# A change to a kernel

A Trainium2 kernel in Tile for eight cores. Each change is traced through the code before it is run; then its result is given, and at the end why.

## The inputs

From the reference program:

~~~python
kernel_name = 'mk_adj_resnorm_d2_adj_r2_eb3365'
~~~

The reference program's inputs, by name, type and shape, before any split over the cores:

~~~text
x: bfloat16 [3072, 128]
adj: bfloat16 [3072, 3072]
L0_gnn_w_h: bfloat16 [384, 128]
L0_gnn_w_hf: bfloat16 [256, 128]
L0_gnn_wq: bfloat16 [2, 128, 128]
L0_gnn_wk: bfloat16 [2, 128, 128]
L0_gnn_wv: bfloat16 [2, 128, 128]
L0_gnn_ffn_w: bfloat16 [2, 128, 128]
L0_gnn_ffn_b: bfloat16 [2, 128]
L1_gnn_W0: bfloat16 [3, 128, 128]
L1_gnn_b0: bfloat16 [128]
L1_gnn_W1: bfloat16 [3, 128, 128]
L1_gnn_b1: bfloat16 [128]
~~~

## The kernel

This version passes the check below.

~~~python
import concourse.bass as bass
from concourse import mybir
from concourse.masks import make_identity
BF = mybir.dt.bfloat16
F32 = mybir.dt.float32
ACT = mybir.ActivationFunctionType
ALU = mybir.AluOpType
R, T, P = 8, 3, 128
GROUPS = [list(range(8))]
ORDER = [(0, 0), (0, 1), (1, 0), (1, 1), (0, 2), (1, 2), (2, 0), (2, 1), (2, 2)]
ORDERED = {mybir.EngineType.PE, mybir.EngineType.Activation, mybir.EngineType.DVE, mybir.EngineType.Pool}
def input_shard_spec():
    return {"adj": (("core_a", "core_b", "hbm"), None)}
def kernel(tc, ins, outs):
    nc = tc.nc
    out = outs[0]
    with (
        tc.sbuf_pool(name="const", bufs=1) as cp,
        tc.sbuf_pool(name="work", bufs=2) as wp,
        tc.psum_pool(name="psum", bufs=2) as pp,
        tc.tile_pool(name="dram", bufs=1, space=bass.MemoryType.DRAM) as dp,
    ):
        Body(tc, nc, ins, out, cp, wp, pp, dp).run()
class Body:
    def __init__(self, tc, nc, ins, out, cp, wp, pp, dp):
        self.tc, self.nc, self.ins, self.out = tc, nc, ins, out
        self.cp, self.wp, self.pp, self.dp = cp, wp, pp, dp
    def c(self, shape, dt, name):
        return self.cp.tile(shape, dt, name=name, tag=name)
    def w(self, shape, dt, name, bufs=2):
        return self.wp.tile(shape, dt, name=name, tag=name, bufs=bufs)
    def bank(self, k, shape, dt, name):
        self.nps = getattr(self, "nps", 0) + 1
        return self.pp.tile(shape, dt, name=f"{name}_{self.nps}", tag=f"ps{self.nps}", bufs=1, offset=2048 * k)
    def big(self, shape, dt, name):
        self.kb = (getattr(self, "kb", -1) + 1) % len(self.slots)
        return self.bank(2 * self.slots[self.kb], shape, dt, name)
    def rot(self, shape, dt, name):
        self.kr = (getattr(self, "kr", -1) + 1) % len(self.rots)
        return self.bank(self.rots[self.kr], shape, dt, name)
    def att_ps(self, shape, dt, name):
        return self.bank(6, shape, dt, name)
    def misc(self, shape, dt, name="misc"):
        self.kmm = (getattr(self, "kmm", -1) + 1) % len(self.miscs)
        return self.bank(self.miscs[self.kmm], shape, dt, name)
    def m1(self, shape, dt, name):
        if self.late:
            self.km = 13 - getattr(self, "km", 6)
            return self.bank(self.km, shape, dt, name)
        return self.misc(shape, dt, name)
    def warm(self, n, rhs, lhs=None):
        ps = self.att_ps([P, 512], F32, "warm")
        for _ in range(n):
            self.nc.tensor.matmul(ps[:, :rhs.shape[-1]], rhs[:, :P] if lhs is None else lhs, rhs, start=True, stop=True)
    def load(self):
        nc, ins = self.nc, self.ins
        self.A = [self.c([P, 3072], BF, f"A{c}") for c in range(T)]
        adj = ins["adj"][:, :].rearrange("(p t) j -> p t j", t=T)
        self.xall = self.c([P, R, T, P], BF, "xall")
        x = ins["x"][:, :].rearrange("(r p t) f -> p r (t f)", r=R, t=T)
        xv = self.xall[:].rearrange("p r t f -> p r (t f)")
        sy, ac = nc.sync, nc.scalar
        for h, q in enumerate((sy, ac)):
            q.dma_start(out=xv[:, h * 4:(h + 1) * 4], in_=x[:, h * 4:(h + 1) * 4])
        self.wh = self.c([P, 3, P], BF, "wh")
        ac.dma_start(out=self.wh[:], in_=ins["L0_gnn_w_h"][:, :].rearrange("(i p) f -> p i f", p=P))
        self.whf = self.c([P, 2, P], BF, "whf")
        ac.dma_start(out=self.whf[:], in_=ins["L0_gnn_w_hf"][:, :].rearrange("(i p) f -> p i f", p=P))
        for h in range(2):
            sy.dma_start(out=self.A[0][:, h * 1536:(h + 1) * 1536], in_=adj[:, 0, h * 1536:(h + 1) * 1536])
        self.nat = {}
        sy.dma_start(out=self.A[1][:], in_=adj[:, 1, :])
        for n in ("wk", "wv", "wq", "ffn_w"):
            self.nat[n] = self.c([P, 2, P], BF, "nat_" + n)
            if n == "ffn_w":
                sy.dma_start(out=self.A[2][:], in_=adj[:, 2, :])
            sy.dma_start(out=self.nat[n][:], in_=ins["L0_gnn_" + n][:, :, :].rearrange("b o f -> o b f"))
        self.fb = self.c([1, 2, P], BF, "fb")
        sy.dma_start(out=self.fb[:], in_=ins["L0_gnn_ffn_b"][:, :].rearrange("(o b) f -> o b f", o=1))
        self.W = {}
        for l in range(2):
            self.W[l] = self.c([P, 3, P], BF, f"W{l}")
            sy.dma_start(out=self.W[l][:], in_=ins[f"L1_gnn_W{l}"][:, :, :].rearrange("k f o -> f k o"))
        self.bb = self.c([1, P], BF, "bb")
        sy.dma_start(out=self.bb[:], in_=ins["L1_gnn_b0"][:].rearrange("(o f) -> o f", o=1))
        sy.dma_start(out=self.b1[0:1, :], in_=ins["L1_gnn_b1"][:].rearrange("(o f) -> o f", o=1))
    def consts(self):
        nc = self.nc
        self.idb = self.c([P, P], BF, "idb")
        self.idf = self.c([P, P], F32, "idf")
        make_identity(nc, self.idb[:])
        make_identity(nc, self.idf[:])
        self.wz = self.c([P, P], BF, "wz")
        nc.vector.memset(self.wz[:], 0.5)
        self.mhalf = self.c([P, 1], F32, "mhalf")
        nc.vector.memset(self.mhalf[:], -0.5)
        self.mone = self.c([P, 1], F32, "mone")
        nc.vector.memset(self.mone[:], -1.0)
        self.ones = self.c([2, P], BF, "ones")
        nc.vector.memset(self.ones[:], 1.0)
        iot = self.c([P, 24], mybir.dt.int32, "iot")
        nc.gpsimd.iota(iot[:], pattern=[[1, 24]], base=0, channel_multiplier=0)
        self.iota = self.c([P, 24], F32, "iota")
        nc.gpsimd.tensor_copy(self.iota[:], iot[:])
        self.off = self.c([P, 3, 8], F32, "off")
        for t in range(T):
            nc.gpsimd.memset(self.off[:, t, :], float(t * R * P))
        warm = self.c([P, 1], F32, "warmt")
        nc.scalar.activation(warm[:], self.mhalf[:], ACT.Tanh)
        self.warm(26, self.wz[:])
        pid = nc.scalar.partition_id()
        self.xl = self.c([P, T * P], BF, "xl")
        nc.scalar.copy(
            self.xl[:], self.xall[:].rearrange("p r t f -> p r (t f)")[:, bass.ds(pid, 1), :].rearrange("p o f -> p (o f)")
        )
    def setup(self):
        nc = self.nc
        V, S, PE = nc.vector, nc.scalar, nc.tensor
        G = self.att_ps([P, 512], F32, "G")
        for i in range(24):
            s = self.xall[:, i // 3, i % 3, :]
            PE.matmul(G[:, :P], s, s, start=(i == 0), stop=(i == 23))
        Gf = self.c([P, P], F32, "Gf")
        V.tensor_copy(Gf[:], G[:, :P])
        ps = self.rot([P, 3, P], BF, "xlps")
        for c in range(T):
            PE.transpose(ps[:, c, :], self.xl[:, c * P:(c + 1) * P], self.idb[:])
        xlT = self.c([P, 3, P], BF, "xlT")
        xlTf = self.c([P, 3, P], F32, "xlTf")
        S.copy(xlTf[:], ps[:])
        self.adj_quarter(0, 0)
        self.adj_quarter(0, 1)
        gx = self.rot([P, T * P], F32, "Gx")
        for c in range(T):
            PE.matmul(gx[:, c * P:(c + 1) * P], xlTf[:, c, :], Gf[:], start=True, stop=True)
        cn2 = self.c([P, T], F32, "cn2")
        rcn = self.c([P, T], F32, "rcn")
        for c in range(T):
            junk = self.w([P, P], F32, "junk")
            V.tensor_tensor_reduce(junk[:], gx[:, c * P:(c + 1) * P], self.xl[:, c * P:(c + 1) * P], 1.0, 0.0, ALU.mult, ALU.add, cn2[:, c:c + 1])
        nc.gpsimd.tensor_tensor(rcn[:], cn2[:], self.mhalf[:].to_broadcast([P, T]), ALU.pow)
        self.adj_quarter(0, 2)
        self.adj_quarter(0, 3)
        wps = self.rot([P, 4, P], BF, "wtps")
        for i, src in enumerate((self.whf[:, 0, :], self.whf[:, 1, :], self.wh[:, 1, :], self.wh[:, 2, :])):
            PE.transpose(wps[:, i, :], src, self.idb[:])
        wt = self.c([P, 4, P], BF, "wt")
        V.tensor_copy(wt[:], wps[:])
        S.copy(xlT[:], ps[:])
        self.xlT, self.wt = xlT, wt
        self.gxs = self.c([P, T, P], F32, "gxs")
        for c in range(T):
            S.mul(self.gxs[:, c, :], gx[:, c * P:(c + 1) * P], rcn[:, c:c + 1])
    def attw(self, b):
        nc, V = self.nc, self.nc.vector
        ps = self.rot([P, 3, P], BF, f"wt_{b}")
        for i, n in enumerate(("wk", "wv", "wq")):
            nc.tensor.transpose(ps[:, i, :], self.nat[n][:, b, :], self.idb[:])
        wqd = self.c([P, 2, 2, 64], BF, f"wqd{b}")
        wkd = self.c([P, 2, 2, 64], BF, f"wkd{b}")
        wv = self.c([P, P], BF, f"wv{b}")
        hd = [ps[:, i, :].rearrange("p (h d) -> p h d", h=2) for i in (0, 2)]
        for d in range(2):
            V.tensor_copy(wkd[:, :, d, :], hd[0])
        V.tensor_copy(wv[:], ps[:, 1, :])
        for d in range(2):
            V.tensor_copy(wqd[:, :, d, :], hd[1])
        self.wqd.append(wqd)
        self.wkd.append(wkd)
        self.wv.append(wv)
    def ffw(self):
        ps = self.rot([P, 2, P], BF, "ffps")
        for b in range(2):
            self.nc.tensor.transpose(ps[:, b, :], self.nat["ffn_w"][:, b, :], self.idb[:])
        ff = self.c([P, 2, P], F32, "ff")
        self.nc.vector.tensor_copy(ff[:], ps[:])
        self.ffT = [ff[:, b, :] for b in range(2)]
        yield
        ps = self.rot([P, 2], F32, "bbps")
        self.nc.tensor.matmul(ps[:, 0:1], self.bb[:], self.ones[0:1, 0:1], start=True, stop=True)
        self.nc.tensor.matmul(ps[:, 1:2], self.fb[:, 0, :], self.ones[0:1, 0:1], start=True, stop=True)
        self.b0T = self.c([P, 1], F32, "b0T")
        self.nc.vector.tensor_copy(self.b0T[:], ps[:, 0:1])
        self.nfb = self.c([P, 1], F32, "nfb")
        self.nc.vector.tensor_scalar(self.nfb[:], ps[:, 1:2], -1.0, None, ALU.mult)
        yield
        ps = self.rot([P, P], F32, "fbps")
        self.nc.tensor.matmul(ps[:], self.ones[0:1, :], self.fb[:, 1, :], start=True, stop=True)
        self.fbb = self.c([P, P], F32, "fbb")
        self.nfbb = self.c([P, P], F32, "nfbb")
        self.nc.vector.tensor_copy(self.fbb[:], ps[:])
        self.nc.vector.tensor_scalar(self.nfbb[:], ps[:], -1.0, None, ALU.mult)
        yield
    def adj_quarter(self, c, u):
        nc = self.nc
        A = self.A[c][:].rearrange("q (r p t) -> q r t p", r=R, t=T)
        if u == 0:
            self.adjT.append(self.c([P, R, T, P], BF, f"adjT{c}"))
        ps = self.rot([P, 2 * T, P], BF, "adjps")
        for i in range(2):
            for t in range(T):
                nc.tensor.transpose(ps[:, i * T + t, :], A[:, u * 2 + i, t, :], self.idb[:])
        dst = self.adjT[c][:, u * 2:u * 2 + 2, :, :].rearrange("p r t n -> p (r t) n")
        (nc.vector.tensor_copy if u % 2 else nc.scalar.copy)(dst, ps[:])
    def y_part(self, c):
        nc, PE = self.nc, self.nc.tensor
        Y = self.rot([P, P], F32, "Yps")
        for i in range(24):
            if c == 0 and i == 12:
                Wps = self.rot([P, 2 * P], F32, "Wps")
                PE.matmul(Wps[:], self.wh[:, 0, :], self.wt[:, 0:2, :].rearrange("p a b -> p (a b)"), start=True, stop=True)
                self.Wf = self.c([P, 2 * P], F32, "Wf")
                nc.vector.tensor_copy(self.Wf[:], Wps[:])
            PE.matmul(Y[:], self.xall[:, i // T, i % T, :], self.adjT[c][:, i // T, i % T, :], start=(i == 0), stop=False)
        PE.matmul(Y[:], self.gxs[:, c, :], self.idf[:], start=False, stop=True)
        Yf = self.w([P, P], F32, "Yf")
        nc.vector.tensor_copy(Yf[:], Y[:])
        self.Yf[c] = Yf
    def f_part(self, c):
        nc, PE, V = self.nc, self.nc.tensor, self.nc.vector
        f0 = self.rot([P, P], F32, "f0")[:]
        PE.matmul(f0, self.wt[:, 2, :], self.xlT[:, c, :], start=True, stop=False)
        PE.matmul(f0, self.Wf[:, :P], self.Yf[c][:], start=False, stop=True)
        r0 = self.w([P, P], F32, "r0")
        V.tensor_scalar(r0[:], f0, 0.0, None, ALU.max)
        f12 = self.rot([P, 2, P], F32, "f12")
        f1, f2 = f12[:, 0, :], f12[:, 1, :]
        PE.matmul(f2, self.wt[:, 3, :], self.xlT[:, c, :], start=True, stop=True)
        PE.matmul(f1, self.Wf[:, P:], self.Yf[c][:], start=True, stop=True)
        t1 = self.w([P, P], F32, "t1")
        V.tensor_tensor(t1[:], r0[:], f1, ALU.mult)
        xh = self.w([P, P], BF, "xTh", bufs=3)
        V.tensor_tensor(xh[:], t1[:], f2, ALU.add)
        xT = self.c([P, P], F32, f"x0_{c}")
        V.tensor_tensor(xT[:], t1[:], f2, ALU.add)
        self.xT[c], self.xh[c] = xT, xh
    def send(self, dst, src, sem, pat):
        self.nsend += 1
        self.cc.remote_dma_broadcast_einops(dst, src, remote_sem=sem, repeat=pat, local_sem=self.s_loc)
        self.sent.append(src)
    def prepare(self, b, c):
        nc, V = self.nc, self.nc.vector
        xh = self.xh[c]
        kk = self.misc([P, 3 * P], F32, "kk")
        for h in range(2):
            nc.tensor.matmul(kk[:, h * P:(h + 1) * P], self.wkd[b][:, h, :, :].rearrange("p a d -> p (a d)"), xh[:], start=True, stop=True)
        nc.tensor.matmul(kk[:, 2 * P:], xh[:], self.wv[b][:], start=True, stop=True)
        kv = self.c([P, 3 * P], BF, f"kv{b}{c}")
        V.tensor_copy(kv[:], kk[:])
        self.send(self.KV[b][c][:], kv[:, :2 * P], self.s_kv[b][c], "R p f -> S p R f")
        self.cc.wait_inc(self.s_kv[b][c], 16, acquire=[self.KV[b][c][:]])
        self.send(self.VV[b][c][:], kv[:, 2 * P:], self.s_vv[b][c], "R p f -> S p R f")
        self.cc.wait_inc(self.s_vv[b][c], 16, acquire=[self.VV[b][c][:]])
        xlo = self.w([P, P], BF, "xTl")
        V.tensor_tensor(xlo[:], self.xT[c][:], xh[:], ALU.subtract)
        yield
        qps = self.misc([P, 2 * P], F32, "qps")
        for h in range(2):
            w = self.wqd[b][:, h, :, :].rearrange("p a d -> p (a d)")
            nc.tensor.matmul(qps[:, h * P:(h + 1) * P], w, xh[:], start=True, stop=False)
            nc.tensor.matmul(qps[:, h * P:(h + 1) * P], w, xlo[:], start=False, stop=True)
        QQ = self.c([P, 2 * P], BF, f"QQ{b}{c}")
        V.tensor_copy(QQ[:], qps[:])
        V.tensor_tensor(QQ[64:, :], qps[64:, :], QQ[64:, :], ALU.subtract)
        self.QQ[b, c] = QQ
        yield
    def epilogue(self, b, c, att):
        nc, V = self.nc, self.nc.vector
        af = self.w([P, P], F32, "af")
        V.tensor_copy(af[:], att)
        if b == 0:
            xpb = self.w([P, P], F32, "xpb")
            V.tensor_scalar(xpb[:], self.xT[c][:], self.nfb[:], None, ALU.subtract)
        yield
        ps = self.m1([P, P], F32, "aT")
        nc.tensor.transpose(ps[:], af[:], self.idf[:])
        aT = self.w([P, P], F32, "aTs")
        V.tensor_copy(aT[:], ps[:])
        yield
        z = self.m1([P, P], F32, "z")
        if b == 0:
            nc.tensor.matmul(z[:], self.ffT[b], aT[:], start=True, stop=True)
            xh = self.w([P, P], BF, "xTh", bufs=3)
            V.scalar_tensor_tensor(xh[:], z[:], self.nfb[:], xpb[:], ALU.max, ALU.add)
            xT = self.c([P, P], F32, f"x1_{c}")
            V.scalar_tensor_tensor(xT[:], z[:], self.nfb[:], xpb[:], ALU.max, ALU.add)
            self.xT[c], self.xh[c] = xT, xh
            yield
            yield from self.prepare(1, c)
            xp = self.m1([P, P], F32, "xn1ps")
            nc.tensor.transpose(xp[:], xT[:], self.idf[:])
            xn = self.c([P, P], F32, f"xn1_{c}")
            V.tensor_tensor(xn[:], xp[:], self.fbb[:], ALU.add)
            self.xN[c] = xn
            yield 1
        else:
            nc.tensor.matmul(z[:], aT[:], self.ffT[b], start=True, stop=True)
            x = self.c([P, P], F32, f"x2_{c}")
            zm = self.w([P, P], F32, "zm")
            V.tensor_tensor(zm[:], z[:], self.nfbb[:], ALU.max)
            V.tensor_tensor(x[:], zm[:], self.xN[c][:], ALU.add)
            junk = self.w([P, P], F32, "junk")
            fl2 = self.w([P, 1], F32, "fl2")
            V.tensor_tensor_reduce(junk[:], x[:], x[:], 1.0, 1e-6 * P, ALU.mult, ALU.add, fl2[:])
            rfl = self.w([P, 1], F32, "rfl")
            nc.gpsimd.tensor_tensor(rfl[:], fl2[:], self.mhalf[:], ALU.pow)
            xb = self.c([P, P], BF, f"xb{c}")
            nc.gpsimd.tensor_copy(xb[:], x[:])
            yield
            xn = self.w([P, P], F32, "xn")
            V.tensor_scalar(xn[:], x[:], rfl[:], None, ALU.mult)
            yield
            ps = self.m1([P, P], F32, "xnT")
            nc.tensor.transpose(ps[:], xn[:], self.idf[:])
            xs = self.c([P, 2 * P], BF, f"xns{c}")
            V.tensor_copy(xs[:, :P], ps[:])
            V.tensor_tensor(xs[:, P:], ps[:], xs[:, :P], ALU.subtract)
            self.xns[c] = xs
            self.send(self.XN[c][:], xs[:], self.s_xn[c], "R p f -> S p R f")
            self.cc.wait_inc(self.s_xn[c], 16, acquire=[self.XN[c][:]])
            self.send(self.XD[c * R * P:(c + 1) * R * P, :].rearrange("(r p) f -> r p f", r=R), xb[:], self.s_xd, "R p f -> S R p f")
            if c == T - 1:
                self.cc.wait_inc(self.s_xd, 48, acquire=[self.XD[:, :]])
            yield
    def step(self, n=1):
        for _ in range(n):
            for g in list(self.side):
                if next(g, StopIteration) is StopIteration:
                    self.side.remove(g)
    def score(self, un):
        nc = self.nc
        b, c, t, u = un
        sc = self.big([P, 4, 2, P], F32, "sc")
        for i in range(4):
            for h in range(2):
                nc.tensor.matmul(sc[:, i, h, :], self.KV[b][t][:, u * 4 + i, h * P:(h + 1) * P], self.QQ[b, c][:, h * P:(h + 1) * P], start=True, stop=True)
        S = self.w([P, 4, 2, P], BF, "S", bufs=4)
        nc.scalar.activation(S[:], sc[:], ACT.Tanh)
        return S
    def av(self, un, S):
        nc = self.nc
        b, c, t, u = un
        if (b, c) not in self.att:
            self.att[b, c] = self.bank(6 - (b + c) % 2, [P, P], F32, "att")
            self.seen[b, c] = 0
        att = self.att[b, c]
        for i in range(4):
            for h in range(2):
                k = self.seen[b, c]
                self.seen[b, c] += 1
                nc.tensor.matmul(
                    att[:, h * 64:(h + 1) * 64], S[:, i, h, :],
                    self.VV[b][t][:, u * 4 + i, h * 64:(h + 1) * 64],
                    start=(k == 0), stop=(k == 47), skip_group_check=True,
                )
        if self.seen[b, c] == 48:
            self.side.append(self.epilogue(b, c, att[:]))
    def unit(self, side=True):
        un = self.units.pop(0)
        self.pend.append((un, self.score(un)))
        if len(self.pend) > 2:
            self.av(*self.pend.pop(0))
        if side:
            self.step()
    def fill(self, n, data):
        ps = self.bank(3, [P, 512], F32, "fill")
        for _ in range(n):
            self.nc.tensor.matmul(ps[:], self.idb[:], data[:, :512], start=True, stop=True)
    def attention(self):
        while self.units:
            self.unit()
        while self.pend:
            self.av(*self.pend.pop(0))
            self.step()
    def cos(self):
        nc, V = self.nc, self.nc.vector
        self.late = True
        self.miscs, self.slots = [7], [0, 1, 2]
        self.cand = [self.c([P, T, 8], F32, f"cand{c}") for c in range(T)]
        self.ci = [self.c([P, T, 8], mybir.dt.uint32, f"ci{c}") for c in range(T)]
        self.Zt = [self.c([P, T], F32, f"Zt{c}") for c in range(T)]
        self.kb = -1
        exs = [self.c([P, 1024], BF, f"ex{i}") for i in range(2)]
        def mm(i, ps, u):
            c, t = ORDER[i]
            hi = self.XN[t][:, u * 4:(u + 1) * 4, 0:P]
            lo = self.XN[t][:, u * 4:(u + 1) * 4, P:]
            lh, ll = self.xns[c][:, :P], self.xns[c][:, P:]
            nc.tensor.matmul(ps[:, u, :], lh, hi, start=True, stop=False)
            nc.tensor.matmul(ps[:, u, :], lh, lo, start=False, stop=False)
            nc.tensor.matmul(ps[:, u, :], ll, hi, start=False, stop=True)
        def vmax(i, ps):
            c, t = ORDER[i]
            V.max(self.cand[c][:, t, :], ps[:].rearrange("p a b -> p (a b)"))
        def soft(i, ps):
            c, t = ORDER[i]
            nm = self.w([P, 1], F32, "nm")
            nc.scalar.mul(nm[:], self.cand[c][:, t, 0:1], -1.0)
            nc.scalar.activation(exs[i % 2][:], ps[:].rearrange("p a b -> p (a b)"), ACT.Exp, bias=nm[:], scale=1.0, accum_out=self.Zt[c][:, t:t + 1])
        def index(i, ps):
            c, t = ORDER[i]
            V.max_index(self.ci[c][:, t, :], self.cand[c][:, t, :], ps[:].rearrange("p a b -> p (a b)"))
        n = len(ORDER)
        ps = [None] * n
        def scan(i):
            ps[i] = self.big([P, 2, 512], F32, "cosps")
            mm(i, ps[i], 0)
            if i == 0:
                self.step()
            mm(i, ps[i], 1)
            if i == 0:
                vmax(i, ps[i])
                self.step()
            else:
                vmax(i, ps[i])
            if i < n - 1:
                soft(i, ps[i])
        def to(g, mark):
            while next(g) != mark:
                pass
        def zipped(gs, mark):
            gs = list(gs)
            while gs:
                for g in list(gs):
                    if next(g) == mark:
                        gs.remove(g)
        scan(0)
        top = {c: self.top3(c) for c in range(T)}
        for i in range(1, n):
            while ORDER[i][0] not in self.xns:
                self.step()
            scan(i)
            if i <= 2:
                self.step()
            if i == 7:
                zipped((top[0], top[1]), "B")
            index(i - 1, ps[i - 1])
            if i == 6:
                zipped((top[0], top[1]), "A")
        while self.side:
            self.step()
        zipped((top[0], top[1]), "C")
        index(n - 1, ps[n - 1])
        to(top[2], "A")
        soft(n - 1, ps[n - 1])
        to(top[2], "B")
        to(top[2], "C")
        zipped((top[0], top[1]), "D")
        self.fill(14, exs[1])
        zipped((top[0], top[1]), "E")
        to(top[2], "D")
        zipped((top[0], top[1]), "F")
        self.fill(6, exs[1])
        to(top[2], "E")
        to(top[2], "F")
    def top3(self, c):
        nc, V = self.nc, self.nc.vector
        cand, Zt = self.cand[c], self.Zt[c]
        cf = cand[:].rearrange("p t e -> p (t e)")
        ids = self.w([P, 24], F32, "ids")
        v8 = self.w([P, 8], F32, "v8")
        V.max(v8[:], cf)
        yield
        V.tensor_tensor(ids[:], self.ci[c][:].rearrange("p t e -> p (t e)"), self.off[:].rearrange("p t e -> p (t e)"), ALU.add)
        yield
        nv = self.w([P, 1], F32, "nv")
        nc.scalar.mul(nv[:], v8[:, 0:1], -1.0)
        wt = self.w([P, T], F32, "wtz")
        nc.scalar.activation(wt[:], cand[:, :, 0], ACT.Exp, bias=nv[:], scale=1.0)
        e3 = self.w([P, 3], F32, "e3")
        nc.scalar.activation(e3[:], v8[:, 0:3], ACT.Exp, bias=nv[:], scale=1.0)
        pos = self.w([P, 8], mybir.dt.uint32, "pos")
        V.max_index(pos[:], v8[:], cf)
        yield
        posf = self.w([P, 3], F32, "posf")
        V.tensor_copy(posf[:], pos[:, 0:3])
        yield
        idxf = self.w([P, 3], F32, "idxf")
        for k in range(3):
            junk = self.w([P, 24], F32, "junk24")
            V.scalar_tensor_tensor(junk[:], self.iota[:], posf[:, k:k + 1], ids[:], ALU.is_equal, ALU.mult, accum_out=idxf[:, k:k + 1])
            yield
        idx = self.w([P, 3], mybir.dt.uint32, "idx")
        V.tensor_copy(idx[:], idxf[:])
        yield
        nb = []
        for k in range(3):
            g = self.w([P, P], BF, f"nb{k}", bufs=3)
            nc.gpsimd.indirect_dma_start(
                out=g[:], out_offset=None, in_=self.XD[:, :],
                in_offset=bass.IndirectOffsetOnAxis(ap=idx[:, k:k + 1], axis=0),
            )
            nb.append(g)
        yield "A"
        Z = self.w([P, 1], F32, "Z")
        jz = self.w([P, T], F32, "jz")
        V.tensor_tensor_reduce(jz[:], wt[:], Zt[:], 1.0, 0.0, ALU.mult, ALU.add, Z[:])
        yield
        rz = self.w([P, 1], F32, "rz")
        V.reciprocal(rz[:], Z[:])
        yield
        nrz = self.w([P, 1], F32, "nrz")
        nc.scalar.mul(nrz[:], rz[:], -1.0)
        cw = self.w([P, 3], F32, "cw")
        cs = self.w([P, 1], F32, "cs")
        nc.scalar.activation(cw[:], e3[:], ACT.Exp, bias=nrz[:], scale=rz[:], accum_out=cs[:])
        yield "B"
        rc = self.w([P, 1], F32, "rc")
        V.reciprocal(rc[:], cs[:])
        yield
        cwn = self.w([P, 3], F32, "cwn")
        V.tensor_scalar(cwn[:], cw[:], rc[:], None, ALU.mult)
        yield
        dg = self.w([P, 3, P], BF, "dg", bufs=3)
        for k in range(3):
            nc.scalar.mul(dg[:, k, :], self.idb[:], cwn[:, k:k + 1])
        yield "C"
        y = self.bank((6, 7, 0)[c], [P, P], F32, "yps")
        nc.tensor.matmul(y[:], self.idb[:], self.xl[:, c * P:(c + 1) * P], start=True, stop=False)
        for k in range(3):
            nc.tensor.matmul(y[:], dg[:, k, :], nb[k][:], start=False, stop=(k == 2))
        mv, rs = yield from self.stats(y)
        yield "D"
        xb = self.w([P, P], BF, "xcb")
        V.tensor_scalar(xb[:], y[:], mv[:, 0:1], rs[:], ALU.subtract, ALU.mult)
        yield
        x1 = self.c([P, P], F32, f"xr_{c}")
        V.tensor_scalar(x1[:], y[:], mv[:, 0:1], rs[:], ALU.subtract, ALU.mult)
        yield
        self.x1[c] = x1
        ps = self.bank((1, 2, 3)[c], [P, P], BF, "xcT")
        nc.tensor.transpose(ps[:], xb[:], self.idb[:])
        xT = self.c([P, P], BF, f"xcT0{c}")
        nc.scalar.copy(xT[:], ps[:])
        yield "E"
        self.conv_in(0, c, xT)
        yield "F"
    def stats(self, y):
        nc, V = self.nc, self.nc.vector
        st = self.w([P, 6], F32, "st")
        V.bn_stats(st[:], y[:])
        yield
        mv = self.w([P, 2], F32, "mv", bufs=3)
        V.bn_aggr(mv[:], st[:])
        yield
        rs = self.w([P, 1], F32, "rs", bufs=3)
        ve = self.w([P, 1], F32, "ve")
        V.tensor_scalar(ve[:], mv[:, 1:2], 1e-5, None, ALU.add)
        nc.gpsimd.tensor_tensor(rs[:], ve[:], self.mhalf[:], ALU.pow)
        yield
        return mv, rs
    def conv_in(self, l, c, xT):
        nc = self.nc
        self.xcT[l][c] = xT
        up = self.bank((6, 7, 6)[c] if l else (4, 5, 4)[c], [P, P], F32, "ups")
        nc.tensor.matmul(up[:], xT[:], self.W2x[l][:], start=True, stop=True)
        u = self.c([P, P], BF, f"u{l}{c}")
        nc.scalar.copy(u[:], up[:])
        self.send(self.U[l][c][:], u[:], self.s_u[l][c], "R p f -> S p R f")
        self.cc.wait_inc(self.s_u[l][c], 16, acquire=[self.U[l][c][:]])
    def accs(self, base):
        return [dict(ps=self.bank(base + c, [P, P], F32, "acc"), n=0) for c in range(T)]
    def mm(self, a, l, r, last):
        self.nc.tensor.matmul(a["ps"][:], l, r, start=(a["n"] == 0), stop=last)
        a["n"] += 1
    def extra(self, a, pairs):
        for l, r in pairs:
            self.mm(a, l, r, False)
    def parts(self, acc, src, transposed, *order):
        for c, t in order:
            for r in range(R):
                a, s = self.adjT[c][:, r, t, :], src[t][:, r, :]
                l, m = (s, a) if transposed else (a, s)
                self.mm(acc[c], l, m, t == T - 1 and r == R - 1)
    def l1(self):
        nc, V = self.nc, self.nc.vector
        W, U, Y = self.W, self.U, self.Y
        x0, x1 = self.xcT
        def fin_y(l, c, acc):
            y = self.c([P, P], BF, f"yy{l}{c}")
            nc.scalar.copy(y[:], acc[c]["ps"][:])
            self.send(Y[l][c][:], y[:], self.s_y[l][c], "R p f -> S p R f")
            self.cc.wait_inc(self.s_y[l][c], 16, acquire=[Y[l][c][:]])
        def elu(c, acc):
            a = acc[c]["ps"][:]
            e = self.w([P, P], F32, "elu", bufs=3)
            nc.scalar.activation(e[:], a, ACT.Exp, bias=self.b0T[:], scale=1.0)
            e2 = self.w([P, P], F32, "elu2", bufs=3)
            V.tensor_scalar(e2[:], e[:], 1.0, -1.0, ALU.min, ALU.add)
            hT = self.c([P, P], BF, f"xcT1{c}")
            V.scalar_tensor_tensor(hT[:], a, self.b0T[:], e2[:], ALU.add, ALU.max)
            return hT
        def out(c, acc):
            a = acc[c]["ps"][:]
            e = self.w([P, P], F32, "elu", bufs=3)
            nc.scalar.activation(e[:], a, ACT.Exp, bias=self.mone[:], scale=1.0)
            yield
            h = self.w([P, P], F32, "hh", bufs=3)
            V.scalar_tensor_tensor(h[:], e[:], 1.0, a, ALU.min, ALU.max)
            yield
            y = self.w([P, P], F32, "yo", bufs=3)
            V.tensor_tensor(y[:], h[:], self.x1[c][:], ALU.add)
            yield
            st = self.w([P, 6], F32, "st3", bufs=3)
            V.bn_stats(st[:], y[:])
            yield
            mv = self.w([P, 2], F32, "mv3", bufs=3)
            V.bn_aggr(mv[:], st[:])
            yield
            ve = self.w([P, 1], F32, "ve3", bufs=3)
            V.tensor_scalar(ve[:], mv[:, 1:2], 1e-5, None, ALU.add)
            rs = self.w([P, 1], F32, "rs3", bufs=3)
            nc.gpsimd.tensor_tensor(rs[:], ve[:], self.mhalf[:], ALU.pow)
            yield
            o = self.c([P, P], BF, f"o{c}")
            V.tensor_scalar(o[:], y[:], mv[:, 0:1], rs[:], ALU.subtract, ALU.mult)
            self.send(self.O[:, :, c, :], o[:], self.s_o[c], "R p f -> S p R f")
            self.cc.wait_inc(self.s_o[c], 16, acquire=[self.O[:, :, c, :]])
            yield
        A = self.accs(0)
        self.parts(A, U[0], False, (0, 0), (1, 0), (0, 1), (1, 1))
        for c in (0, 1):
            self.extra(A[c], [(x0[c][:], W[0][:, 1, :])])
        self.parts(A, U[0], False, (0, 2))
        fin_y(0, 0, A)
        self.parts(A, U[0], False, (1, 2))
        fin_y(0, 1, A)
        self.parts(A, U[0], False, (2, 0), (2, 1))
        self.extra(A[2], [(x0[2][:], W[0][:, 1, :])])
        self.parts(A, U[0], False, (2, 2))
        fin_y(0, 2, A)
        B = self.accs(3)
        for c in range(T):
            self.extra(B[c], [(self.W02[0][:], x0[c][:])])
        self.parts(B, Y[0], True, (0, 0), (1, 0), (0, 1), (1, 1), (0, 2))
        h0 = elu(0, B)
        self.parts(B, Y[0], True, (1, 2))
        h1 = elu(1, B)
        self.parts(B, Y[0], True, (2, 0))
        self.conv_in(1, 0, h0)
        self.parts(B, Y[0], True, (2, 1))
        self.conv_in(1, 1, h1)
        self.parts(B, Y[0], True, (2, 2))
        h2 = elu(2, B)
        C = self.accs(0)
        for c in range(2):
            self.extra(C[c], [(x1[c][:], W[1][:, 1, :])])
        self.conv_in(1, 2, h2)
        self.parts(C, U[1], False, (0, 0), (1, 0), (0, 1), (1, 1), (0, 2))
        fin_y(1, 0, C)
        self.parts(C, U[1], False, (1, 2))
        fin_y(1, 1, C)
        self.extra(C[2], [(x1[2][:], W[1][:, 1, :])])
        self.parts(C, U[1], False, (2, 0), (2, 1), (2, 2))
        fin_y(1, 2, C)
        D = self.accs(3)
        for c in range(T):
            self.extra(D[c], [
                (x1[c][:], self.W02[1][:]), (self.ones[:], self.b1[:]),
            ])
        self.parts(D, Y[1], False, (0, 0), (1, 0), (0, 1), (1, 1), (0, 2))
        g = [out(c, D) for c in range(T)]
        next(g[0])
        self.parts(D, Y[1], False, (1, 2))
        next(g[1])
        self.parts(D, Y[1], False, (2, 0), (2, 1), (2, 2))
        for _ in range(5):
            next(g[0])
            next(g[1])
        for i in (2, 2, 0, 2, 1):
            next(g[i])
        ov = self.out[:, :].rearrange("(r p t) f -> p r t f", r=R, t=T)
        nc.sync.dma_start(out=ov[:, :, 0, :], in_=self.O[:, :, 0, :])
        for _ in g[2]:
            pass
        nc.sync.dma_start(out=ov[:, :, 1:3, :], in_=self.O[:, :, 1:3, :])
    def run(self):
        nc, tc = self.nc, self.tc
        self.xT, self.xh, self.xN, self.QQ, self.xns, self.x1 = {}, {}, {}, {}, {}, {}
        self.fy, self.Yf, self.att, self.side = {}, {}, {}, []
        self.xcT = [{}, {}]
        self.seen = {}
        self.late = False
        self.miscs = [7, 6]
        self.slots, self.rots = [0, 1], [0, 1, 2, 3, 4, 5]
        self.units = [(b, c, t, u) for b in range(2) for c, t in ORDER for u in range(2)]
        self.pend = []
        self.KV = [[self.c([P, R, 2 * P], BF, f"KV{b}{t}") for t in range(T)] for b in range(2)]
        self.VV = [[self.c([P, R, P], BF, f"VV{b}{t}") for t in range(T)] for b in range(2)]
        self.XN = [self.c([P, R, 2 * P], BF, f"XN{t}") for t in range(T)]
        self.XD = self.dp.tile([T * R * P, P], BF, name="XD")
        self.U = [[self.c([P, R, P], BF, f"U{l}{t}") for t in range(T)] for l in range(2)]
        self.Y = [[self.c([P, R, P], BF, f"Y{l}{t}") for t in range(T)] for l in range(2)]
        self.O = self.c([P, R, T, P], BF, "O")
        bufs = [x[:] for b in (*self.KV, *self.VV) for x in b] + [x[:] for x in self.XN] + [self.XD[:, :]]
        bufs += [x[:] for g in (*self.U, *self.Y) for x in g] + [self.O[:]]
        self.b1 = self.c([2, P], BF, "b1")
        nc.vector.memset(self.b1[:], 1.0)
        self.load()
        with tc.manual_schedule(engines=ORDERED):
            self.consts()
            with tc.collective(replica_groups=GROUPS, shared_outs=bufs, sems=32) as cc:
                self.cc = cc
                s = iter(cc.sems)
                self.s_kv = [[next(s) for _ in range(T)] for _ in range(2)]
                self.s_vv = [[next(s) for _ in range(T)] for _ in range(2)]
                self.s_xn = [next(s) for _ in range(T)]
                self.s_xd = next(s)
                self.s_u = [[next(s) for _ in range(T)] for _ in range(2)]
                self.s_y = [[next(s) for _ in range(T)] for _ in range(2)]
                self.s_o = [next(s) for _ in range(T)]
                self.s_loc = next(s)
                self.nsend, self.sent = 0, []
                self.body()
                cc.wait_inc(
                    self.s_loc, self.nsend * nc.gpsimd.remote_dma_broadcast_local_sem_inc,
                    acquire_for_writing=self.sent, block_collective=True,
                )
    def body(self):
        nc = self.nc
        self.adjT, self.wqd, self.wkd, self.wv = [], [], [], []
        self.setup()
        p = [self.prepare(0, c) for c in range(T)]
        self.y_part(0)
        self.attw(0)
        self.adj_quarter(1, 0)
        self.f_part(0)
        self.adj_quarter(1, 1)
        self.adj_quarter(1, 2)
        next(p[0])
        self.adj_quarter(1, 3)
        self.y_part(1)
        self.adj_quarter(2, 0)
        self.f_part(1)
        next(p[0])
        self.adj_quarter(2, 1)
        self.adj_quarter(2, 2)
        next(p[1])
        self.adj_quarter(2, 3)
        self.y_part(2)
        self.rots = [4, 5]
        self.unit(False)
        self.f_part(2)
        self.unit(False)
        next(p[1])
        next(p[2])
        self.miscs = [7]
        self.unit(False)
        self.unit(False)
        self.unit(False)
        self.rots = [4]
        self.attw(1)
        ff = self.ffw()
        for g in (ff, ff, ff, p[2]):
            self.unit(False)
            next(g)
        self.miscs = [4, 7]
        self.W02, self.W2x = [], []
        for l in range(2):
            n = self.c([P, P], BF, f"W02{l}")
            nc.gpsimd.tensor_tensor(n[:], self.W[l][:, 0, :], self.W[l][:, 2, :], ALU.subtract)
            self.W02.append(n)
            n = self.c([P, P], BF, f"W2x{l}")
            nc.gpsimd.tensor_scalar(n[:], self.W[l][:, 2, :], 2.0, None, ALU.mult)
            self.W2x.append(n)
        self.attention()
        self.rots = [4, 5]
        self.cos()
        self.l1()
~~~

## The check

Each version is built for the chip and then run in the instruction-level simulator with its race detector on. The run must end, and the outputs must be finite and agree with the reference within bounds. A version can fail by a data race, a semaphore race, a deadlock, NaN or inf, wrong values, a read of memory that it has not written, or a refusal by the build. The simulator fills memory that was never written with NaN and refuses most reads of bytes that still belong to an earlier tile. Tile gives a tile its slot at its first write; tiles of one tag take their slots in the order in which the code first writes them, while other ready work may be reordered; a deadlock over slots is found when the kernel is built.

## Change 1, to the kernel above

~~~diff
--- before.py
+++ after.py
@@ -139,6 +139,7 @@
             junk = self.w([P, P], F32, "junk")
             V.tensor_tensor_reduce(junk[:], gx[:, c * P:(c + 1) * P], self.xl[:, c * P:(c + 1) * P], 1.0, 0.0, ALU.mult, ALU.add, cn2[:, c:c + 1])
         nc.gpsimd.tensor_tensor(rcn[:], cn2[:], self.mhalf[:].to_broadcast([P, T]), ALU.pow)
+        S.copy(xlT[:], ps[:])
         self.adj_quarter(0, 2)
         self.adj_quarter(0, 3)
         wps = self.rot([P, 4, P], BF, "wtps")
@@ -146,7 +147,6 @@
             PE.transpose(wps[:, i, :], src, self.idb[:])
         wt = self.c([P, 4, P], BF, "wt")
         V.tensor_copy(wt[:], wps[:])
-        S.copy(xlT[:], ps[:])
         self.xlT, self.wt = xlT, wt
         self.gxs = self.c([P, T, P], F32, "gxs")
         for c in range(T):
@@ -201,11 +201,13 @@
             for t in range(T):
                 nc.tensor.transpose(ps[:, i * T + t, :], A[:, u * 2 + i, t, :], self.idb[:])
         dst = self.adjT[c][:, u * 2:u * 2 + 2, :, :].rearrange("p r t n -> p (r t) n")
-        (nc.vector.tensor_copy if u % 2 else nc.scalar.copy)(dst, ps[:])
-    def y_part(self, c):
+        (nc.vector.tensor_copy if u % 2 and (c, u) != (2, 3) else nc.scalar.copy)(dst, ps[:])
+    def y_part(self, c, hook=None):
         nc, PE = self.nc, self.nc.tensor
         Y = self.rot([P, P], F32, "Yps")
         for i in range(24):
+            if i == 12 and hook:
+                hook()
             if c == 0 and i == 12:
                 Wps = self.rot([P, 2 * P], F32, "Wps")
                 PE.matmul(Wps[:], self.wh[:, 0, :], self.wt[:, 0:2, :].rearrange("p a b -> p (a b)"), start=True, stop=True)
@@ -341,7 +343,7 @@
         nc = self.nc
         b, c, t, u = un
         if (b, c) not in self.att:
-            self.att[b, c] = self.bank(6 - (b + c) % 2, [P, P], F32, "att")
+            self.att[b, c] = self.bank(5 + (b + c) % 2, [P, P], F32, "att")
             self.seen[b, c] = 0
         att = self.att[b, c]
         for i in range(4):
@@ -722,9 +724,9 @@
         self.setup()
         p = [self.prepare(0, c) for c in range(T)]
         self.y_part(0)
-        self.attw(0)
         self.adj_quarter(1, 0)
         self.f_part(0)
+        self.attw(0)
         self.adj_quarter(1, 1)
         self.adj_quarter(1, 2)
         next(p[0])
@@ -737,18 +739,17 @@
         self.adj_quarter(2, 2)
         next(p[1])
         self.adj_quarter(2, 3)
-        self.y_part(2)
         self.rots = [4, 5]
         self.unit(False)
+        self.y_part(2, lambda: self.unit(False))
+        self.unit(False)
         self.f_part(2)
+        self.rots = [4]
+        next(p[1])
         self.unit(False)
-        next(p[1])
+        self.miscs = [7]
         next(p[2])
-        self.miscs = [7]
         self.unit(False)
-        self.unit(False)
-        self.unit(False)
-        self.rots = [4]
         self.attw(1)
         ff = self.ffw()
         for g in (ff, ff, ff, p[2]):
~~~

### Trace

1. Hunks in order.
 - `setup`: `S.copy(xlT[:], ps[:])` moves up, before `adj_quarter(0, 2)`; it reads tile `xlps`.
 - `adj_quarter`: quarter (2,3) is evacuated by ACT instead of DVE.
 - `y_part`: gains `hook`, called at i == 12.
 - `score`/`av`: the `att` bank changes from `6 - (b + c) % 2` to `5 + (b + c) % 2`.
 - `body`, first: `attw(0)` moves after `f_part(0)`, which shifts the `rot` counter.
 - `body`, second: `rots = [4, 5]` and one unit come before `y_part(2)`, a unit runs inside it, a third precedes `f_part(2)`, and `rots = [4]` and `miscs = [7]` move.

2. The `xlT` copy. Does the source exist by then? `PE.transpose(ps[:, c, :], ...)` fills all three blocks, and `S.copy(xlTf[:], ps[:])` already reads them earlier. The consumers are in `f_part`, later. `wtps` reuses the bank of `xlps` and only gets its release earlier. Harmless.

3. The ACT evacuation of (2,3). The operands are bf16 PSUM to bf16 SBUF, the form quarters 0 and 2 use already. ScalarE may read PSUM at any dtype. The destination slice is unchanged.

4. The `rot` counter, run by hand over six banks. Setup: xlps 0, adj00 1, adj01 2, Gx 3, adj02 4, adj03 5, wtps 0. `y_part(0)`: Yps 1, Wps 2. Then adj10 3, f0 4, f12 5, attw(0) 0, adj11 1, adj12 2, adj13 3. `y_part(1)`: Yps 4. Then adj20 5, f0 0, f12 1, adj21 2, adj22 3, adj23 4, leaving kr = 4. Does Gx in bank 3 survive to its last reader? `S.mul(self.gxs...)` is in `setup`, before adj10 on PE waits for it; the reader depends on nothing later. No cycle there. Moving `attw(0)` is also fine for its data: `wkd` and `wv` are first read by `next(p[0])`, which still follows.

5. With `rots = [4, 5]`, kr goes 4 → (4+1)%2 = 1: Yps of `y_part(2)` is bank 5. Next f0 gives index 0, bank 4, and f12 gives index 1, bank 5.

6. When is the first `att` opened? `unit` calls `av` once `len(self.pend) > 2`. The unit before `y_part(2)` leaves pend 1, the hook unit leaves 2, and the unit after `y_part(2)` reaches 3 and runs `av` on (0,0,0,0). Its tile is (b,c) = (0,0), bank 5 + 0 = 5. Its first write waits for Yps, whose reader `V.tensor_copy(Yf[:], Y[:])` is already issued. That wait ends.

7. The hook unit itself: score tiles use `slots` [0, 1], so banks 0-1 and 2-3, while Yps sits in 5. Its un is (0,0,0,1), needing KV[0][0] and QQ[0,0], both produced by the two `next(p[0])` calls. Closed by those calls.

8. Now `f_part(2)`: `f12 = self.rot([P, 2, P], F32, "f12")` lands in bank 5 while att(0,0) holds only 8 of its 48 matmuls. Can att be released before f12's first write? Its remaining writes come from later `av` calls, ending at `stop=(k == 47)`, and its last read is `V.tensor_copy(af[:], att)` in `epilogue`. All those matmuls follow f12's on PE, and `ORDERED` contains PE, so they cannot be hoisted over it.

9. Data forms the same ring: units (0,0,2,u) read KV[0][2], which `prepare(0, 2)` sends from `self.xh[2]`, made in `f_part(2)` from f12. So f12 waits for att, and att waits for f12, in both orders of reasoning. The earlier arrangement kept (0,0) in bank 6 and opened it only after `f_part(2)`, so rots [4, 5] never met it.

10. Could f12 share the bank without waiting? The tags are distinct, but both tiles take `offset=2048 * k` with k = 5, so the slots are the same bytes. Tile waits for the earlier tile's release, so an unordered access is not what happens.

11. Remaining places. `misc` in `next(p[1])` may use bank 6 with miscs [7, 6], but att(0,1) opens in 6 much later. `rots = [4]` for `attw(1)` and `ffw` avoids 5. These add no fault.

12. Weighing: one certain fault, on every schedule: f12 in bank 5 behind an unfinished att(0,0). The forecast is a slot deadlock, found when the kernel is built, before any values arise.

Verdict before the run: it deadlocks (chance of passing: 3 in 100).

### Result

The version deadlocked.

~~~text
concourse.bass_interp.DeadlockException: Deadlock detected!
Tile f12_35_596 (needed by I-597, InstMatmult from kernel.py::230) is waiting for a slot of tag 'ps35' of pool 'psum' (bufs=1); live tiles on the bytes of that tag's free slots: att_33_582.
If tiles on the same bytes must be live at the same time, give one of them other bytes, for example with offset= or a larger ring window.
Core 0, ins I-598, InstMatmult from kernel.py::231 deadlocked waiting for instruction I-597, InstMatmult from kernel.py::230 to start in instruction I-598
Core 0, ins I-600, InstTensorTensor from kernel.py::233 deadlocked waiting for instruction I-597, InstMatmult from kernel.py::230 to complete in instruction I-600
Core 0, ins I-600, InstTensorTensor from kernel.py::233 deadlocked waiting for instruction I-598, InstMatmult from kernel.py::231 to complete in instruction I-600
Core 0, ins I-602, InstTensorTensor from kernel.py::235 deadlocked waiting for instruction I-597, InstMatmult from kernel.py::230 to complete in instruction I-602
Core 0, ins I-602, InstTensorTensor from kernel.py::235 deadlocked waiting for instruction I-600, InstTensorTensor from kernel.py::233 to complete in instruction I-602
Core 0, ins I-604, InstTensorTensor from kernel.py::237 deadlocked waiting for instruction I-600, InstTensorTensor from kernel.py::233 to complete in instruction I-604
Core 0, ins I-604, InstTensorTensor from kernel.py::237 deadlocked waiting for instruction I-602, InstTensorTensor from kernel.py::235 to start in instruction I-604
Core 0, ins I-606, InstMatmult from kernel.py::262 deadlocked waiting for instruction I-598, InstMatmult from kernel.py::231 to start in instruction I-606
Core 0, ins I-607, InstMatmult from kernel.py::263 deadlocked waiting for instruction I-606, InstMatmult from kernel.py::262 to start in instruction I-607
Core 0, ins I-608, InstMatmult from kernel.py::262 deadlocked waiting for instruction I-607, In
~~~

## Trying a fix

Step 8 found it: `f12_35_596`, needed by I-597, waits on bank 5 for `att_33_582`, whose remaining matmuls follow on PE. `f_part(2)` must rotate without bank 5. Restoring bank 6 for att(0,0) would instead meet `qps` of `next(p[1])`. The message is cut at I-608.

~~~diff
--- before.py
+++ after.py
@@ -744,6 +744,6 @@
         self.y_part(2, lambda: self.unit(False))
         self.unit(False)
+        self.rots = [4]
         self.f_part(2)
-        self.rots = [4]
         next(p[1])
         self.unit(False)
~~~

Both `f0` and `f12` now take bank 4. The first write of `f12` waits only for the `r0` read of `f0`, already ahead on DVE, so att(0,0) keeps bank 5 alone. The second `qps` of core row 1 uses bank 6 and is copied out before att(0,1) opens there. Later att tiles alternate after their `af` reads. The remaining risk is a hidden fault in the new unit order, though its KV and QQ tiles are traced as produced in time. Chance of passing: 91 in 100.

The patched version passed the check.

The run confirms that the forecast deadlock is gone and no hidden fault appears in the check; the patched version was not run on a chip. The patch cures the fault and keeps every hunk, with `self.rots = [4]` one line earlier. It gives up separate banks for `f0` and `f12` in `f_part(2)`, so `f12` waits for the `r0` read. The `qps` in bank 6 is the only one of `prepare(0, 1)`; its index 1 is the value of `c`, not a row of cores. Another place, not run, is `6 - (b + c) % 2` in `av`, with `self.miscs = [7]` before the second `next(p[1])`.

## Why change 1 failed

The slot rule decides the case: `bank` places every tile at `offset=2048 * k`, so two tiles with the same k share bytes, and the later one waits for the last use of the earlier. An `att` tile is in use from its first `av` to the `af` copy after matmul 48, and `manual_schedule` keeps PE in code order. The kernel before the change was protected twice: by bank 6 for att(0,0), and by a first `av` that followed `f_part(2)`.

On a chip. The build stops while the instructions are being ordered, so no program exists and nothing reaches a chip.

The trace in hindsight. The forecast was right. Steps 5, 6 and 8 decided it, and they hold, as do the rotor count in step 4 and the data ring in step 9. The message settles step 10: the tiles share bytes and the later one waits, despite distinct tags. It names no second fault, and the patched version passed, which agrees with step 11's finding that the remaining places add none.

To carry over. When a change swaps accumulator banks or opens an accumulator earlier, run the rotating bank counter forward from its last value and check that no tile that the in-order engine first writes between the accumulator's first and last matmul covers its bank. A tile first written after the last matmul only waits for the accumulator's last read, and is safe as long as that read does not itself wait for the tile.
